# A change to a kernel

A Trainium2 kernel in Tile. Each change is traced through the code before it is run; then its result is given, and at the end why.

## The inputs

From the reference program:

~~~python
kernel_name = 'mk_gnn_ffn_d2_gnn_r8_b6f683'
~~~

The reference program's inputs, by name, type and shape:

~~~text
x: float32 [6250, 256]
src: int32 [106250]
dst: int32 [106250]
edge_attr_256: float32 [106250, 256]
edge_weight: float32 [106250]
node_vec1: float32 [6250, 1]
L0_gnn_W1: float32 [256, 128]
L0_gnn_b1: float32 [128]
L0_gnn_W2: float32 [128, 256]
L0_gnn_b2: float32 [256]
L0_ffn_router_w1: float32 [256, 128]
L0_ffn_router_b1: float32 [128]
L0_ffn_router_w2: float32 [128, 6]
L0_ffn_router_b2: float32 [6]
L0_ffn_expert_w1: float32 [6, 256, 256]
L0_ffn_expert_b1: float32 [6, 256]
L0_ffn_expert_w2: float32 [6, 256, 256]
L0_ffn_expert_b2: float32 [6, 256]
L0_ffn_expert_w3: float32 [6, 256, 256]
L0_ffn_expert_b3: float32 [6, 256]
L1_gnn_W_dense: float32 [256, 256]
L1_gnn_b_dense: float32 [256]
L1_gnn_W_edge: float32 [256, 256]
L1_gnn_b_edge: float32 [256]
L1_gnn_W_out: float32 [256, 256]
L1_gnn_b_out: float32 [256]
L1_ffn_gamma: float32 [256]
L1_ffn_beta: float32 [256]
L1_ffn_Wr: float32 [256, 8]
L1_ffn_br: float32 [8]
L1_ffn_W1: float32 [8, 256, 512]
L1_ffn_b1: float32 [8, 512]
L1_ffn_W2: float32 [8, 512, 256]
L1_ffn_b2: float32 [8, 256]
~~~

## The kernel

This version passes the check below. Parts that the changes do not touch are left out, as marked.

~~~python
from contextlib import ExitStack
import concourse.bass as bass
import concourse.tile as tile
from concourse import mybir
from concourse.masks import make_identity
F32 = mybir.dt.float32
FR = mybir.dt.float32r
BF = mybir.dt.bfloat16
I32 = mybir.dt.int32
AF = mybir.ActivationFunctionType
OP = mybir.AluOpType
AX = mybir.AxisListType
P = 128
N = 6250
D = 256
HID = 128
E = 106250
NT = 831
NTF = 830
TAIL = E - NTF * P
NB = 49
LASTN = N - (NB - 1) * P
W = 96
GN = [384] * 15 + [256, 234]
NG = len(GN)
GS = [sum(GN[:g]) for g in range(NG)]
GB = [(n + P - 1) // P for n in GN]
NBM = 3
GM = NBM * P
SG = [list(range(0, 3)), list(range(3, 7)), list(range(7, 11)), list(range(11, 15)), [15, 16]]
YC = 4
NYC = (NT + YC - 1) // YC
LN2 = 0.6931471805599453
EPS = 1e-5
BASE = [min(max(int(round((P * t + P / 2) / 17.0 - W / 2)), 0), N - W) for t in range(NT)]
BANK = [max(g for g in range(NG) if GS[g] <= b) for b in BASE]
OFF = [BASE[t] - GS[BANK[t]] for t in range(NT)]
TEND = [max(t for t in range(NT) if BANK[t] == g) for g in range(NG)]
SGI = [i for i, gs in enumerate(SG) for g in gs]
SGB = [sum(GB[g] for g in s) for s in SG]
SGM = [(2 * sum(GN[g] for g in s) + 8 * (P - 1)) // P for s in SG]
SGBM, SGMM = max(SGB), max(SGM)
W1C = 2 * 512 + 4
def blocks(g):
    return [(i, min(P, GN[g] - i * P)) for i in range(GB[g])]
class Kern:
    def __init__(self, ctx, tc, I, O, dbg=None):
        self.ctx, self.tc, self.nc, self.I, self.O = ctx, tc, tc.nc, I, O
        self.dbg = dbg or {}
    def pool(self, stack, name, bufs=1, psum=False):
        if psum:
            return stack.enter_context(self.tc.tile_pool(name=name, bufs=bufs, space=bass.MemoryType.PSUM))
        return stack.enter_context(self.tc.tile_pool(name=name, bufs=bufs))
    def mm3(self, out, ah, al, bh, bl, start, stop):
        mm = self.nc.tensor.matmul
        mm(out, ah, bh, start=start, stop=False, skip_group_check=True)
        mm(out, ah, bl, start=False, stop=False, skip_group_check=True)
        mm(out, al, bh, start=False, stop=stop, skip_group_check=True)
    def split(self, hi, lo, src, eng="v"):
        nc = self.nc
        if eng == "v":
            nc.vector.tensor_copy(hi, src)
        else:
            nc.scalar.copy(hi, src)
        nc.vector.tensor_tensor(lo, src, hi, op=OP.subtract)
    def bcast(self, pool, name, ap, n, eng=None):
        t = pool.tile([P, n], F32, name=name)
        (eng or self.nc.sync).dma_start(t, bass.AP(tensor=ap.tensor, offset=ap.offset, ap=[[0, P], [1, n]]))
        return t
    def bias_rows(self, pool, tmp, name, ap, n):
        nc = self.nc
        b = self.bcast(tmp, "bias_f", ap, n)
        out = pool.tile([P, n], BF, name=name)
        hi = tmp.tile([P, n], BF, name="bias_hi")
        r1 = tmp.tile([P, n], F32, name="bias_r1")
        mid = tmp.tile([P, n], BF, name="bias_mid")
        r2 = tmp.tile([P, n], F32, name="bias_r2")
# ... lines 78 to 86 left out
    def mish_tables(self, tmp):
        nc = self.nc
        nc.scalar.activation(tmp, tmp, AF.Exp)
        nc.scalar.activation(tmp, tmp, AF.Square, bias=1.0)
        nc.scalar.activation(tmp, tmp, AF.Ln, bias=1.0)
        nc.scalar.activation(tmp, tmp, AF.Exp, scale=-1.0, bias=self.ln2)
    def setup(self):
        nc, I, ctx = self.nc, self.I, self.ctx
        c = self.const = self.pool(ctx, "const")
        self.dram = ctx.enter_context(self.tc.tile_pool(name="dram", bufs=1, space=bass.MemoryType.DRAM))
        d = self.dram
        self.t_sup = d.tile([N, HID], F32, name="t_sup")
        self.t_h = d.tile([N, HID], F32, name="t_h")
        self.t_nxd = d.tile([N, D], F32, name="t_nxd")
        self.t_x2 = d.tile([N, D], F32, name="t_x2")
        self.t_x3 = d.tile([N, D], F32, name="t_x3")
        self.t_xe = [d.tile([m * P, D], F32, name=f"t_xe{i}") for i, m in enumerate(SGM)]
        self.t_ye = [d.tile([m * P, D], F32, name=f"t_ye{i}") for i, m in enumerate(SGM)]
        self.t_y = [d.tile([P, YC * D], F32, name=f"t_y{j}") for j in range(NYC)]
        self.src = c.tile([P, NT], I32, name="src")
        self.wgt = c.tile([P, NT], F32, name="wgt")
        self.rel = c.tile([P, NT], F32, name="rel")
# ... lines 109 to 112 left out
        self.iota = c.tile([P, P], F32, name="iota")
        nc.gpsimd.iota(self.iota, pattern=[[1, P]], base=0, channel_multiplier=0,
                       allow_small_or_imprecise_dtypes=True)
        self.ident = c.tile([P, P], F32, name="ident")
        make_identity(nc, self.ident)
        self.nident = c.tile([P, P], F32, name="nident")
        self.ones_b = c.tile([P, P], BF, name="ones_b")
        nc.vector.memset(self.ones_b, 1.0)
        self.zero_b = c.tile([P, 512], BF, name="zero_b")
        nc.vector.memset(self.zero_b, 0.0)
        self.ln2 = c.tile([P, 1], F32, name="ln2")
        nc.vector.memset(self.ln2, LN2)
        self.sq8 = c.tile([P, 1], F32, name="sq8")
        nc.vector.memset(self.sq8, 0.125 ** 0.5)
        self.rank = c.tile([P, 8], F32, name="rank")
        for i in range(8):
            nc.vector.memset(self.rank[:, i:i + 1], 8.0 - i)
    def edge_tables(self, tmp):
        nc, I = self.nc, self.I
        dst = tmp.tile([P, NT], I32, name="dst_i")
        base = tmp.tile([P, NT], I32, name="base_i")
        dstf = tmp.tile([P, NT], F32, name="dst_f")
        basef = tmp.tile([P, NT], F32, name="base_f")
# ... lines 136 to 147 left out
        bad = tmp.tile([P, NT], F32, name="bad")
        self.badp = self.const.tile([P, 2], F32, name="badp")
        self.ysum = self.const.tile([P, NYC], F32, name="ysum")
# ... lines 151 to 155 left out
    def rstd(self, pool, out, var):
# ... lines 157 to 159 left out
        v = pool.tile(sh, F32, name="rs_v")[:m, :n]
        i = pool.tile(sh, I32, name="rs_i")[:m, :n]
        t = pool.tile(sh, F32, name="rs_t")[:m, :n]
# ... lines 163 to 165 left out
        for _ in range(3):
# ... lines 167 to 169 left out
    def layernorm(self, pool, xn, x, nb):
        nc = self.nc
        st6 = pool.tile([P, 4, 6], F32, name="ln_st")
        mv = pool.tile([P, 4, 2], F32, name="ln_mv")
        rs = pool.tile([P, 4], F32, name="ln_rs")
        for b in range(nb):
            nc.vector.bn_stats(st6[:, b], x[:, b])
            nc.vector.bn_aggr(mv[:, b], st6[:, b])
        self.rstd(pool, rs[:, :nb], mv[:, :nb, 1])
        for b in range(nb):
            nc.vector.tensor_scalar(xn[:, b], x[:, b], mv[:, b, 0:1], rs[:, b:b + 1], op0=OP.subtract, op1=OP.mult)
    def act_set(self, i):
        nc = self.nc
        nc.scalar.add_instruction(mybir.InstLoadActFuncSet(
            name=nc.get_next_instruction_name(), act_func_set_id=i, ins=[], outs=[],
            engine=mybir.EngineType.Activation))
    def support(self, st, zpool):
# ... lines 187 to 189 left out
        w1 = p1.tile([P, 2, HID], F32, name="sw1")
        nc.sync.dma_start(w1, I["L0_gnn_W1"].rearrange("(k p) n -> p k n", p=P))
        cm = p1.tile([P, P], F32, name="cm")
        nc.vector.memset(cm, 1.0 / D)
        pc = zpool.tile([P, YC, D], F32, name="z")
# ... lines 195 to 200 left out
        for j in range(nch):
# ... lines 202 to 204 left out
            xs = p3.tile([P, 4, D], F32, name="sx")
            xt = p3.tile([P, 2, 4 * P], F32, name="sxt")
# ... lines 207 to 211 left out
            st6 = p3.tile([P, 4, 6], F32, name="st6")
            mv = p3.tile([P, 4, 2], F32, name="mv")
            rs = p3.tile([P, 4], F32, name="rs")
            ps = zpool.tile([P, YC, D], F32, name="z")
# ... lines 216 to 225 left out
            so = p3.tile([P, 4, HID], F32, name="so")
# ... lines 227 to 232 left out
    def gather(self, pool, name, table, t, out=None):
        nc = self.nc
        g = out if out is not None else pool.tile([P, HID], F32, name=name)
        nc.gpsimd.indirect_dma_start(out=g, out_offset=None, in_=table,
                                     in_offset=bass.IndirectOffsetOnAxis(ap=self.src[:, t:t + 1], axis=0))
        return g
    def select(self, pool, t, weighted):
        nc = self.nc
        s = pool.tile([P, W], F32, name="sel")
        if weighted:
            nc.vector.tensor_scalar(s, self.iota[:, :W], self.rel[:, t:t + 1], self.wgt[:, t:t + 1],
                                    op0=OP.is_equal, op1=OP.mult)
        else:
            nc.vector.tensor_scalar(s, self.iota[:, :W], self.rel[:, t:t + 1], None, op0=OP.is_equal)
        return s
    def y_gen(self, st, zpool):
        nc, I = self.nc, self.I
        yp1 = self.pool(st, "y1")
        with ExitStack() as s2:
            tmp = self.pool(s2, "ytmp")
            be = self.bias_rows(yp1, tmp, "be", I["L1_gnn_b_edge"], D)
            wf = tmp.tile([P, 2, D], F32, name="wef")
            nc.scalar.dma_start(wf, I["WeT"].rearrange("(k p) n -> p k n", p=P))
            wh = yp1.tile([P, 2, D], FR, name="weh")
            wl = yp1.tile([P, 2, D], FR, name="wel")
# ... lines 258 to 262 left out
        ld, sp, zt, et = {}, {}, {}, {}
        CH = YC * P
        def load(j2):
            e0 = j2 * 2 * CH
            n = min(2 * CH, E - e0)
            if n <= 0:
                return
            t = pl.tile([P, 2, 2 * CH], F32, name="ea")
            if n < 2 * CH:
                nc.gpsimd.memset(t[:, :, n:], 0.0)
            nc.sync.dma_start(t[:, :, :n], I["eaT"][:, e0:e0 + n].rearrange("(k p) n -> p k n", p=P))
            ld[j2] = t
        def split(j):
            if j >= NYC:
                return
            h = ps.tile([P, 2, CH], FR, name="eah")
            l = ps.tile([P, 2, CH], FR, name="eal")
            s = ld[j // 2][:, :, (j % 2) * CH:(j % 2 + 1) * CH]
            self.split(h, l, s)
            sp[j] = (h, l)
        def tiles(j):
            return min(YC, NT - j * YC)
# ... lines 285 to 291 left out
        for j in range(NYC + 2):
            if j < NYC:
# ... lines 294 to 297 left out
                z = zt[j] = zpool.tile([P, YC, D], F32, name="z")
# ... lines 299 to 305 left out
                e = et[j] = pe.tile([P, YC, D], F32, name="e")
# ... lines 307 to 311 left out
            if 1 <= j <= NYC:
                n1 = tiles(j - 1)
                o = po.tile([P, YC, D], F32, name="yo")
# ... lines 315 to 318 left out
    def phase1(self):
        nc, I = self.nc, self.I
        with ExitStack() as st:
# ... lines 322 to 335 left out
            b1 = hp.tile([P, 1], F32, name="b1")
            nc.sync.dma_start(b1, I["L0_gnn_b1"].rearrange("(p o) -> p o", o=1))
            total = NYC * 3052.0
            state = dict(spent=0.0, y=y, side=[])
            def on_group(g, ps, tail):
                tl, gen = self.h_group(g, ps, tail, hp, tpool, b1)
                state["side"].append(gen)
                return tl
            def bg(t):
                for gen in list(state["side"]):
                    if next(gen, None) is None:
                        state["side"].remove(gen)
                if t % 40 == 20:
                    next(w0, None)
                while state["spent"] < total * (t + 1) / NT:
                    v = next(y, None)
                    if v is None:
                        state["spent"] = 1e30
                        break
                    state["spent"] += v
# ... lines 356 to 363 left out
    def edge_pass(self, gp, sp, apool, table, on_group, bg):
        nc = self.nc
        LA, LS = 12, 12
        gt, se = {}, {}
        for t in range(LA):
            gt[t] = self.gather(gp, "gt", table, t)
        for t in range(LS):
            se[t] = self.select(sp, t, True)
        ps = None
        tail = None
        for t in range(NT):
            if t + LA < NT:
                gt[t + LA] = self.gather(gp, "gt", table, t + LA)
            if t + LS < NT:
                se[t + LS] = self.select(sp, t + LS, True)
            g = BANK[t]
            if t == 0 or BANK[t - 1] != g:
                ps = apool.tile([P, 512], F32, name="agg")
                nc.tensor.matmul(ps, self.zero_b[:, :P], self.zero_b, start=True, stop=True, skip_group_check=True)
            nc.tensor.matmul(ps[:, OFF[t]:OFF[t] + W], gt.pop(t), se.pop(t), start=False, stop=True,
                             skip_group_check=True)
            if t == TEND[g]:
                tail = on_group(g, ps, tail)
            bg(t)
    def evict(self, pool, out, ps, tail, n):
        nc = self.nc
        if tail is not None:
            nc.vector.tensor_tensor(out[:, :W], ps[:, :W], tail, op=OP.add)
            nc.scalar.copy(out[:, W:n], ps[:, W:n])
        else:
            nc.scalar.copy(out[:, :n], ps[:, :n])
    def h_group(self, g, ps, tail, hp, tpool, b1):
# ... lines 396 to 398 left out
        hT = hp.tile([P, GM], F32, name="hT")
        if tail is not None:
            nc.vector.tensor_tensor(hT[:, :W], ps[:, :W], tail, op=OP.add)
            nc.scalar.activation(hT[:, W:n], ps[:, W:n], AF.Relu, bias=b1)
            nc.scalar.activation(hT[:, :W], hT[:, :W], AF.Relu, bias=b1)
        else:
            nc.scalar.activation(hT[:, :n], ps[:, :n], AF.Relu, bias=b1)
        tl = None
        if g < NG - 1:
            tl = hp.tile([P, W], F32, name="tail")
            nc.vector.tensor_copy(tl, ps[:, GN[g]:GN[g] + W])
        def rest():
            yield 0
            pt = tpool.tile([P, 4, P], F32, name="pt")
# ... lines 413 to 415 left out
            hs = hp.tile([P, NBM, P], F32, name="hs")
            nf = n // P
            nc.scalar.copy(hs[:, :nf], pt[:, :nf])
            nc.sync.dma_start(self.t_h[GS[g]:GS[g] + nf * P].rearrange("(b p) d -> p b d", p=P), hs[:, :nf])
            if n % P:
                m = n % P
                nc.scalar.copy(hs[:m, nf], pt[:m, nf])
                nc.sync.dma_start(self.t_h[GS[g] + nf * P:GS[g] + n], hs[:m, nf])
            yield 0
        return tl, rest()
    def rows(self, table, g):
        n0, n = GS[g], GN[g]
        nf = n // P
        r = [(table[n0:n0 + nf * P].rearrange("(b p) d -> p b d", p=P), slice(0, P), slice(0, nf))]
        if n % P:
            r.append((table[n0 + nf * P:n0 + n][:, None, :], slice(0, n % P), slice(nf, nf + 1)))
        return r
    def load_rows(self, t, table, g, eng=None):
        eng = eng or self.nc.sync
        if GN[g] % P:
            self.nc.vector.memset(t[:, GN[g] // P], 0.0)
        for ap, p, b in self.rows(table, g):
            eng.dma_start(t[p, b], ap)
    def store_rows(self, table, t, g, eng=None):
        for ap, p, b in self.rows(table, g):
            (eng or self.nc.sync).dma_start(ap, t[p, b])
    def top2(self, pool, wf, l, nb, ne, soft, sel=None):
        nc = self.nc
        v = nc.vector
        def new(name, n=ne):
            return pool.tile([P, NBM, 8], F32, name=name)[:, :nb, :n]
        def bc(a):
            return a.to_broadcast([P, nb, ne])
        mx, lp, eq, oh1, oh2, l2, m2 = (new("t_mx", 1), new("t_lp"), new("t_eq"), new("t_o1"), new("t_o2"),
                                        new("t_l2"), new("t_m2", 1))
        if sel is not None:
            oh1, oh2 = sel[:2]
        rank = self.rank[:, None, :ne].to_broadcast([P, nb, ne])
        v.tensor_reduce(mx, l, axis=AX.X, op=OP.max)
        v.tensor_tensor(lp, l, bc(mx), op=OP.subtract)
        if soft:
            v.tensor_scalar(lp, lp, -87.3, None, op0=OP.max)
        def first_max(oh, x, m):
            v.tensor_reduce(m, x, axis=AX.X, op=OP.max)
            v.tensor_tensor(eq, x, bc(m), op=OP.is_equal)
            v.tensor_tensor(eq, eq, rank, op=OP.mult)
            v.tensor_reduce(mx, eq, axis=AX.X, op=OP.max)
            v.tensor_tensor(oh, eq, bc(mx), op=OP.is_equal)
        first_max(oh1, lp, m2)
        v.scalar_tensor_tensor(l2, oh1, -3e38, lp, op0=OP.mult, op1=OP.min)
        first_max(oh2, l2, m2)
        w1, w2 = sel[2:] if sel is not None else (new("t_w1", 1), new("t_w2", 1))
        if soft:
            p, s = new("t_p"), new("t_s", 1)
            nc.scalar.activation(p, lp, AF.Exp)
            v.tensor_reduce(s, p, axis=AX.X, op=OP.add)
            v.reciprocal(s, s)
            v.tensor_tensor(p, p, bc(s), op=OP.mult)
            v.tensor_tensor(l2, oh2, oh1, op=OP.subtract)
            v.tensor_tensor(l2, l2, p, op=OP.mult)
            v.tensor_reduce(w2, l2, axis=AX.X, op=OP.add)
            nc.scalar.activation(w2, w2, AF.Exp)
            v.tensor_scalar(w1, w2, 1.0, None, op0=OP.add)
            v.reciprocal(w1, w1)
            v.tensor_tensor(w2, w2, w1, op=OP.mult)
        else:
            nc.scalar.activation(w1, m2, AF.Tanh, scale=-0.5)
            v.tensor_scalar(w2, w1, -0.5, 0.5, op0=OP.mult, op1=OP.add)
            v.tensor_scalar(w1, w1, 0.5, 0.5, op0=OP.mult, op1=OP.add)
        if sel is not None:
            return
        v.tensor_tensor(oh1, oh1, bc(w1), op=OP.mult)
        v.tensor_tensor(oh2, oh2, bc(w2), op=OP.mult)
        v.tensor_tensor(wf, oh1, oh2, op=OP.add)
    def weights0(self, wp, stage):
        nc, I = self.nc, self.I
        self.w0 = {}
        for e in range(6):
            for li, nm in enumerate(("L0_ffn_expert_w1", "L0_ffn_expert_w2", "L0_ffn_expert_w3")):
                f = stage.tile([P, 2, D], F32, name="w0f")
                nc.sync.dma_start(f, I[nm][e].rearrange("(k p) n -> p k n", p=P))
                h = wp.tile([P, 2, D], FR, name=f"w0h_{e}_{li}")
                l = wp.tile([P, 2, D], FR, name=f"w0l_{e}_{li}")
                self.split(h, l, f)
                self.w0[e, li] = (h, l)
                yield
    def phase2(self, general=False):
        nc, I = self.nc, self.I
        with ExitStack() as st:
            apool = self.pool(st, "aps2", bufs=2, psum=True)
            hps = self.pool(st, "hps", bufs=3, psum=True)
            ops = self.pool(st, "ops", bufs=2, psum=True)
            tps = self.pool(st, "tps2", bufs=1, psum=True)
            c = self.pool(st, "c2")
            with ExitStack() as s2:
# ... lines 511 to 513 left out
                rf = tmp.tile([P, 2, HID], F32, name="rw1f")
                nc.sync.dma_start(rf, I["L0_ffn_router_w1"].rearrange("(k p) n -> p k n", p=P))
                rwh = c.tile([P, 2, HID], FR, name="rw1h")
                rwl = c.tile([P, 2, HID], FR, name="rw1l")
                self.split(rwh, rwl, rf)
            w2 = c.tile([P, D], F32, name="gw2")
            nc.sync.dma_start(w2, I["L0_gnn_W2"])
            rw2 = c.tile([P, 6], F32, name="rw2")
            nc.sync.dma_start(rw2, I["L0_ffn_router_w2"])
            rb1 = c.tile([P, 1], F32, name="rb1")
# ... lines 524 to 526 left out
            for li, nm in enumerate(("L0_ffn_expert_b1", "L0_ffn_expert_b2")):
                t = c.tile([P, 6, 2], F32, name=f"eb{li}")
                nc.sync.dma_start(t, I[nm].rearrange("e (m p) -> p e m", p=P))
                eb.append(t)
            b3 = c.tile([32, D], F32, name="b3")
            nc.vector.memset(b3, 0.0)
            nc.sync.dma_start(b3[:6], I["L0_ffn_expert_b3"])
            wd = c.tile([P, 2, D], F32, name="wd")
            nc.sync.dma_start(wd, I["WdT"].rearrange("(k p) n -> p k n", p=P))
            wfs = []
            for i in range(2):
                t = c.tile([P, 4, 32], F32, name=f"wf{i}")
                nc.vector.memset(t, 0.0)
                wfs.append(t)
            gp = self.pool(st, "g2", bufs=16)
            sp = self.pool(st, "s2", bufs=16)
            p1 = self.pool(st, "p2a", bufs=1)
            p2 = self.pool(st, "p2b", bufs=2)
            p3 = self.pool(st, "p2c", bufs=3)
            S = {}
            def on_group(g, ps, tail):
                nb = len(blocks(g))
                if not general:
                    bg.catch_up(g - 1)
                aT = p2.tile([P, GM], F32, name="a2T")
                self.evict(p2, aT, ps, tail, nb * P)
                tl = None
                if g < NG - 1:
                    tl = p2.tile([P, W], F32, name="tail")
                    nc.vector.tensor_copy(tl, ps[:, GN[g]:GN[g] + W])
                xr = p3.tile([P, NBM, D], F32, name="xr")
                self.load_rows(xr, I["x"], g)
                S[g] = dict(aT=aT, x=xr, nb=nb)
                queue.append(g)
                return tl
            def pre(g):
# ... lines 563 to 566 left out
                for b0 in range(0, nb, 2):
                    o = ops.tile([P, 2, D], F32, name="o")
                    for b in range(b0, min(b0 + 2, nb)):
                        nc.tensor.matmul(o[:, b - b0], self.ones_b, b2, start=True, stop=False, skip_group_check=True)
                        nc.tensor.matmul(o[:, b - b0], s["aT"][:, b * P:(b + 1) * P], w2, start=False, stop=True,
                                         skip_group_check=True)
                    m = min(2, nb - b0)
                    nc.vector.tensor_tensor(x[:, b0:b0 + m], x[:, b0:b0 + m], o[:, :m], op=OP.add)
                    yield 1082
                xn = p1.tile([P, NBM, D], F32, name="xn")
# ... lines 577 to 580 left out
                xh = s["xh"] = p2.tile([P, 2, GM], FR, name="xh")
                xl = s["xl"] = p2.tile([P, 2, GM], FR, name="xl")
                for k in range(2):
                    tp = tps.tile([P, 512], F32, name="tp")
# ... lines 585 to 590 left out
                o = ops.tile([P, 2, D], F32, name="o").rearrange("p a b -> p (a b)")
                for k in range(2):
                    self.mm3(o[:, :n], rwh[:, k], rwl[:, k], xh[:, k, :n], xl[:, k, :n], k == 0, k == 1)
                rh = p1.tile([P, GM], F32, name="rh")
# ... lines 595 to 597 left out
                o = ops.tile([P, 2, D], F32, name="o").rearrange("p a b -> p (a b)")[:, :4 * 6] \
# ... lines 599 to 601 left out
                lg = p1.tile([P, 4, 6], F32, name="lg")
# ... lines 603 to 610 left out
                tp = tps.tile([P, 512], F32, name="tp")
                for b in range(nb):
                    nc.tensor.transpose(tp[:32, b * P:(b + 1) * P], wf[:, b], self.ident)
                wT = p1.tile([32, GM], F32, name="wT")
                nc.scalar.copy(wT[:, :n], tp[:32, :n])
                yield 654
                for b0 in range(0, nb, 2):
                    o = ops.tile([P, 2, D], F32, name="o")
# ... lines 619 to 623 left out
            def hidden(g, e, li, ih, il):
# ... lines 625 to 627 left out
                hf = p2.tile([P, 2, GM], F32, name="hf")
                hh = p3.tile([P, 2, GM], FR, name="hh")
                hl = p3.tile([P, 2, GM], FR, name="hl")
                for m in range(2):
                    ps = hps.tile([P, 512], F32, name="hps")
                    ms = slice(m * P, (m + 1) * P)
                    for i, (a, b) in enumerate(((wh, ih), (wl, ih), (wh, il))):
                        for k in range(2):
                            nc.tensor.matmul(ps[:, :n], a[:, k, ms], b[:, k, :n], start=(i == 0 and k == 0),
                                             stop=(i == 2 and k == 1), skip_group_check=True)
                    for t in (hh, hf):
                        nc.scalar.activation(t[:, m, :n], ps[:, :n], AF.Relu, bias=eb[li][:, e, m:m + 1])
# ... lines 640 to 642 left out
            def last(g, e):
                s = S[g]
                nb, x, wf = s["nb"], s["x"], s["wf"]
                hh, hl = s.pop((e, 1))
                wh, wl = self.w0[e, 2]
                for b0 in range(0, nb, 2):
                    o = ops.tile([P, 2, D], F32, name="o")
                    for b in range(b0, min(b0 + 2, nb)):
                        for k in range(2):
                            sl = slice(b * P, (b + 1) * P)
                            self.mm3(o[:, b - b0], hh[:, k, sl], hl[:, k, sl], wh[:, k], wl[:, k], k == 0, k == 1)
                    for b in range(b0, min(b0 + 2, nb)):
                        nc.vector.scalar_tensor_tensor(x[:, b], o[:, b - b0], wf[:, b, e:e + 1], x[:, b],
                                                       op0=OP.mult, op1=OP.add)
                    yield 1308
            def experts(g):
# ... lines 659 to 667 left out
                for li, e in seq:
                    if li == 0:
                        yield from hidden(g, e, 0, s["xh"], s["xl"])
                    elif li == 1:
                        yield from hidden(g, e, 1, *s.pop((e, 0)))
                    else:
                        yield from last(g, e)
            def post(g):
# ... lines 676 to 678 left out
                self.store_rows(self.t_x2, x, g)
                xn = p1.tile([P, NBM, D], F32, name="xn")
# ... lines 681 to 684 left out
                xT = p1.tile([P, 2, GM], F32, name="x2T")
                for k in range(2):
                    tp = tps.tile([P, 512], F32, name="tp")
# ... lines 688 to 691 left out
                z = p1.tile([P, NBM, D], F32, name="zd")
                for b0 in range(0, nb, 2):
                    o = ops.tile([P, 2, D], F32, name="o")
                    m = min(2, nb - b0)
                    for b in range(b0, b0 + m):
                        nc.tensor.matmul(o[:, b - b0], self.ones_b, bd, start=True, stop=False, skip_group_check=True)
# ... lines 698 to 702 left out
                e = p1.tile([P, NBM, D], F32, name="ed")
                nc.vector.tensor_scalar(e[:, :nb], z[:, :nb], 20.0, None, op0=OP.min)
                self.mish_tables(e[:, :nb])
                xd = p1.tile([P, NBM, D], F32, name="xd")
                nc.vector.scalar_tensor_tensor(xd[:, :nb], e[:, :nb], -1.0, z[:, :nb], op0=OP.add, op1=OP.mult)
                self.store_rows(self.t_nxd, xd, g)
                del S[g]
            queue = []
            if general:
                self.general_pass(st, apool, self.t_h, on_group, (pre, experts, post))
                return
            bg = Background(queue, pre, experts, post, 47000.0 / 51, 8)
            zero = c.tile([P, 4 * D], F32, name="zero_f")
            nc.vector.memset(zero, 0.0)
            fill = [(i, j) for i in range(len(SG)) for j in range(0, SGM[i], 4)]
            def tick(t):
                bg.tick(t)
                if t % 20 == 10 and fill:
                    i, j = fill.pop(0)
                    n = min(4, SGM[i] - j)
                    nc.sync.dma_start(self.t_xe[i][j * P:(j + n) * P].rearrange("(p a) d -> p (a d)", p=P),
                                      zero[:, :n * D])
            self.edge_pass(gp, sp, apool, self.t_h, on_group, tick)
            assert not fill
            bg.finish()
    def weights1(self, c, tmp):
        nc, I = self.nc, self.I
        self.fb2 = self.bias_rows(c, tmp, "fb2", I["L1_ffn_b2"].rearrange("e d -> (e d)"), 8 * D)
        w1 = self.fw1 = c.tile([P, 8, W1C], F32, name="fw1")
        w2 = self.fw2 = c.tile([P, 8, 4 * D], F32, name="fw2")
        def load():
            for e in range(8):
                nc.sync.dma_start(w1[:, e, :1024].rearrange("p (k n) -> p k n", k=2),
                                  I["L1_ffn_W1"][e].rearrange("(k p) n -> p k n", p=P))
                nc.sync.dma_start(w1[:, e, 1024:], I["L1_ffn_b1"][e].rearrange("(m p) -> p m", p=P))
                yield
                nc.sync.dma_start(w2[:, e].rearrange("p (k n) -> p k n", k=4),
                                  I["L1_ffn_W2"][e].rearrange("(k p) n -> p k n", p=P))
                yield
        return load()
    def phase3(self, general=False):
        nc, I = self.nc, self.I
        v = nc.vector
        ET = mybir.EngineType
        with ExitStack() as st:
            apool = self.pool(st, "aps3", bufs=3, psum=True)
            hps = self.pool(st, "hps3", bufs=2, psum=True)
            ops = self.pool(st, "ops3", bufs=2, psum=True)
            tps = self.pool(st, "tps3", bufs=1, psum=True)
            c = self.pool(st, "c3")
            with ExitStack() as s2:
                tmp = self.pool(s2, "c3tmp")
                bo = self.bias_rows(c, tmp, "bor", I["L1_gnn_b_out"], D)
            wo = c.tile([P, 2, D], F32, name="wo")
# ... lines 757 to 759 left out
            wr = c.tile([P, 2, 8], F32, name="wr")
            nc.sync.dma_start(wr, I["L1_ffn_Wr"].rearrange("(k p) n -> p k n", p=P))
            br = self.bcast(c, "br", I["L1_ffn_br"], 8)
            with ExitStack() as s2:
                wload = self.weights1(c, self.pool(s2, "c3tmp2"))
            pcol = c.tile([P, 1], F32, name="pcol")
            nc.gpsimd.iota(pcol, pattern=[[0, 1]], base=0, channel_multiplier=1, allow_small_or_imprecise_dtypes=True)
            lower = c.tile([P, P], BF, name="lower")
            v.tensor_scalar(lower, self.iota, pcol, None, op0=OP.is_gt)
            rowm = c.tile([P, 1], F32, name="rowm")
            v.tensor_scalar(rowm, pcol, float(LASTN), None, op0=OP.is_lt)
            if not general:
                gp = self.pool(st, "g3", bufs=4)
                yp = self.pool(st, "y3", bufs=3)
                mp = self.pool(st, "m3", bufs=2)
# ... lines 775 to 780 left out
            S = {}
            self.act_set(10)
            def on_group(g, ps, tail):
                nb = len(blocks(g))
                n = nb * P
                if not general:
                    bg.catch_up(g - 1)
                rT = p1.tile([P, 2, GM], F32, name="rT")
                tl = p2.tile([P, 2, W], F32, name="tail3") if g < NG - 1 else None
                for k in range(2):
                    self.evict(p2, rT[:, k], ps[k], None if tail is None else tail[:, k], n)
                    if tl is not None:
                        v.tensor_copy(tl[:, k], ps[k][:, GN[g]:GN[g] + W])
                x = p2.tile([P, NBM, D], F32, name="x3")
                self.load_rows(x, self.t_x2, g)
                S[g] = dict(rT=rT, x=x, nb=nb)
                if not general:
                    bg.add(g)
                return tl
            def wait(n):
                for _ in range(n):
                    yield
            def pre(g):
# ... lines 804 to 806 left out
                z = p1.tile([P, NBM, D], F32, name="zo")
                q = p1.tile([P, NBM, D], F32, name="qo")
                for b0 in range(0, nb, 2):
                    o = ops.tile([P, 2, D], F32, name="o")
# ... lines 811 to 828 left out
                xn = xp.tile([P, NBM, D], F32, name="xn3")
# ... lines 830 to 833 left out
                xT = p1.tile([P, 2, GM], F32, name="x3T")
                for k in range(2):
                    tp = tps.tile([P, 512], F32, name="tp")
# ... lines 837 to 841 left out
                o = ops.tile([P, 2, D], F32, name="o").rearrange("p a b -> p (a b)")[:, :NBM * 8] \
# ... lines 843 to 846 left out
                lg = p1.tile([P, NBM, 8], F32, name="lg3")
                v.tensor_tensor(lg[:, :nb], o[:, :nb], br[:, None, :].to_broadcast([P, nb, 8]), op=OP.add)
                i = SGI[g]
                if g == SG[i][0]:
                    t = S["sg", i] = {nm: sgp.tile([P, SGBM, 8], F32, name="sg_" + nm) for nm in ("o1", "o2", "rk")}
                    t["w1"] = sgp.tile([P, SGBM, 1], F32, name="sg_w1")
                    t["w2"] = sgp.tile([P, SGBM, 1], F32, name="sg_w2")
                    t["n"] = sgp.tile([P, 8], F32, name="sg_n")
# ... lines 855 to 863 left out
                mk = p2.tile([P, NBM, 8], BF, name="mk")
# ... lines 865 to 868 left out
                o = ops.tile([P, 2, D], F32, name="o").rearrange("p a b -> p (a b)")[:, :(NBM + 1) * 8] \
# ... lines 870 to 879 left out
            def dispatch(i):
                t = S["sg", i]
                nb = t["nb"]
                ni = p1.tile([P, 8], I32, name="d_ni")
                tl = p1.tile([P, 8], F32, name="d_tl")
                cm = p1.tile([P, 8], F32, name="d_cm")
                c2 = p1.tile([P, 8], F32, name="d_c2")
# ... lines 887 to 901 left out
                for nm in ("o1", "o2"):
                    o = t[nm][:, :nb]
                    v.tensor_tensor(o, o, rk, op=OP.mult)
                    f = p1.tile([P, SGBM, 1], F32, name="d_f" + nm)
                    v.tensor_reduce(f[:, :nb], o, axis=AX.X, op=OP.add)
                    s = sgp.tile([P, SGBM], I32, name="d_s" + nm)
# ... lines 908 to 910 left out
                ef = p1.tile([P, SGMM], F32, name="d_ef")
# ... lines 912 to 916 left out
                te = t["te"] = sgp.tile([P, SGMM], I32, name="d_te")
# ... lines 918 to 930 left out
            def slot_load(i, j):
                xe = p3.tile([P, D], F32, name="xe")
                nc.sync.dma_start(xe, self.t_xe[i][j * P:(j + 1) * P])
                return dict(i=i, j=j, xe=xe)
            def slot_turn(s):
                i, j = s["i"], s["j"]
                t = S["sg", i]
                e = s["e"] = nc.values_load(t["te"][0:1, j:j + 1], engines={ET.PE, ET.DVE}, min_val=0, max_val=7)
                wc = s["wc"] = p2.tile([P, W1C], F32, name="wc")
                v.tensor_copy(wc, self.fw1.rearrange("p e n -> p (e n)")[:, bass.ds(e * W1C, W1C)])
                tp = tps.tile([P, 512], F32, name="tp")
                for k in range(2):
                    nc.tensor.transpose(tp[:, k * P:(k + 1) * P], s["xe"][:, k * P:(k + 1) * P], self.ident)
                s["xT"] = p2.tile([P, D], F32, name="xeT")
                nc.scalar.copy(s["xT"], tp[:, :D])
            def slot_up(s):
                wc, xT = s["wc"], s["xT"]
                ps = hps.tile([P, 4, P], F32, name="hps3")
                h = s["h"] = p2.tile([P, 4, P], F32, name="h3")
                for m in range(4):
                    for k in range(2):
                        a = k * 512 + m * P
                        nc.tensor.matmul(ps[:, m], wc[:, a:a + P], xT[:, k * P:(k + 1) * P], start=(k == 0),
                                         stop=(k == 1))
                for m in range(4):
                    nc.scalar.activation(h[:, m], ps[:, m], AF.Gelu, bias=wc[:, 1024 + m:1025 + m])
            def slot_down(s):
                i, j, e, h = s["i"], s["j"], s["e"], s["h"]
                o = ops.tile([P, 2, D], F32, name="o")[:, 0]
                nc.tensor.matmul(o, self.ones_b, self.fb2[:, bass.ds(e * D, D)], start=True, stop=False,
                                 skip_group_check=True)
                w2 = self.fw2.rearrange("p e n -> p (e n)")
                for m in range(4):
                    nc.tensor.matmul(o, h[:, m], w2[:, bass.ds(e * (4 * D) + m * D, D)], start=False, stop=(m == 3),
                                     skip_group_check=True)
                y = p3.tile([P, D], F32, name="ye")
                v.tensor_copy(y, o)
                nc.sync.dma_start(self.t_ye[i][j * P:(j + 1) * P], y)
            slot = (slot_load, slot_turn, slot_up, slot_down)
            def combine(i):
# ... lines 971 to 973 left out
                for g in SG[i]:
                    for b, m in blocks(g):
                        n0 = GS[g] + b * P
                        x = p3.tile([P, D], F32, name="cx")
                        nc.sync.dma_start(x[:m], self.t_x3[n0:n0 + m])
                        for k in range(2):
                            y = p3.tile([P, D], F32, name=f"cy{k}")
                            nc.gpsimd.indirect_dma_start(
                                out=y[:m], out_offset=None, in_=self.t_ye[i],
                                in_offset=bass.IndirectOffsetOnAxis(ap=t["sl"][k][:m, j:j + 1], axis=0))
                            v.scalar_tensor_tensor(x[:m], y[:m], t["w1" if k == 0 else "w2"][:m, j], x[:m],
                                                   op0=OP.mult, op1=OP.add)
                        nc.sync.dma_start(self.O["out"][n0:n0 + m], x[:m])
                        j += 1
                        yield
            if general:
                for _ in wload:
                    pass
                def finish(g):
                    i = SGI[g]
                    if g == SG[i][-1]:
                        yield from dispatch(i)
                        for j in range(SGM[i]):
                            s = slot_load(i, j)
                            for f in slot[1:]:
                                f(s)
                        yield from combine(i)
                self.general_msgs(st, apool, ops, on_group, (pre, finish))
                return
            bg = Experts(pre, dispatch, slot, combine)
            LA, LS, LY = 3, 12, 2
            gt, se, yt, mt = {}, {}, {}, {}
            def tiles(j):
                return min(YC, NT - j * YC)
            def gath(j):
                if j >= NYC:
                    return
                g4 = gt[j] = gp.tile([P, YC, D], F32, name="g4")
                for i in range(tiles(j)):
                    self.gather(None, None, self.t_nxd, j * YC + i, out=g4[:, i])
            def yload(j):
                if j >= NYC:
                    return
                y = yt[j] = yp.tile([P, YC, D], F32, name="yt")
                n = tiles(j)
                nc.sync.dma_start(y[:, :n], self.t_y[j][:, :n * D].rearrange("p (a b) -> p a b", b=D))
            def msg(j):
                if j >= NYC:
                    return
                n = tiles(j)
                g4, y = gt.pop(j), yt.pop(j)
                nc.vector.tensor_tensor(y[:, :n], g4[:, :n], y[:, :n], op=OP.add)
                m = mt[j] = mp.tile([P, YC, D], F32, name="msg")
                nc.scalar.activation(m[:, :n], y[:, :n], AF.Relu, scale=-1.0)
# ... lines 1028 to 1031 left out
            for t in range(LS):
                se[t] = self.select(sp, t, False)
            msg(0)
            ps = tail = None
            for t in range(NT):
# ... lines 1037 to 1041 left out
                if t + LS < NT:
                    se[t + LS] = self.select(sp, t + LS, False)
                g = BANK[t]
                if t == 0 or BANK[t - 1] != g:
                    ps = [apool.tile([P, 512], F32, name="agg3") for _ in range(2)]
                    nb = len(blocks(g))
                    xd = p1.tile([P, NBM, D], F32, name="xdg")
                    self.load_rows(xd, self.t_nxd, g)
                    for k in range(2):
                        nc.tensor.matmul(ps[k], self.zero_b[:, :P], self.zero_b, start=True, stop=True,
                                         skip_group_check=True)
                        for b in range(nb):
                            nc.tensor.matmul(ps[k][:, b * P:(b + 1) * P], xd[:, b, k * P:(k + 1) * P], self.nident,
                                             start=False, stop=True, skip_group_check=True)
                s = se.pop(t)
                for k in range(2):
                    nc.tensor.matmul(ps[k][:, OFF[t]:OFF[t] + W], mt[j][:, t % YC, k * P:(k + 1) * P], s, start=False,
                                     stop=True, skip_group_check=True)
                if t == TEND[g]:
                    tail = on_group(g, ps, tail)
                bg.tick(t)
                if t % 8 == 4:
                    next(wload, None)
            bg.finish()
    def bad_flag(self):
        nc = self.nc
        with ExitStack() as st:
            tmp = self.pool(st, "bf")
            ps = self.pool(st, "bfps", psum=True)
            ok = tmp.tile([P, NYC], F32, name="ok")
            b = tmp.tile([P, 2], F32, name="b")
            nc.vector.tensor_scalar(ok, self.ysum, 2.0 ** 60, None, op0=OP.is_lt)
            nc.vector.tensor_reduce(b[:, 0:1], ok, axis=AX.X, op=OP.add)
            nc.vector.tensor_scalar(b[:, 0:1], b[:, 0:1], -1.0, float(NYC), op0=OP.mult, op1=OP.add)
            nc.vector.tensor_tensor(b[:, 0:1], b[:, 0:1], self.badp[:, 0:1], op=OP.add)
            nc.vector.tensor_tensor(b[:, 0:1], b[:, 0:1], self.badp[:, 1:2], op=OP.add)
            nc.vector.tensor_scalar(b[:, 0:1], b[:, 0:1], 0.0, None, op0=OP.is_gt)
            o = ps.tile([P, 512], F32, name="bfo")
            ones = tmp.tile([P, P], F32, name="bf1")
            nc.vector.memset(ones, 1.0)
            nc.tensor.matmul(o[:, 0:1], ones, b[:, 0:1], start=True, stop=True)
            self.flag = self.const.tile([P, 1], I32, name="flag")
            nc.vector.tensor_copy(self.flag, o[:, 0:1])
        return nc.values_load(self.flag[0:1, 0:1], min_val=0, max_val=P)
    def general_tables(self, pool, i, last):
        nc, I = self.nc, self.I
        n = NT - NYC * YC + YC if last else YC
        t = {}
        for nm, dt in (("src", I32), ("dst", I32), ("w", F32)):
            v = t[nm] = pool.tile([P, YC], dt, name="gn_" + nm)
            if not last:
                nc.sync.dma_start(v, I[nm + "_m"][:, bass.ds(i * YC, YC)])
            else:
                nc.vector.memset(v, -1 if nm == "dst" else 0)
                nc.sync.dma_start(v[:, :n - 1], I[nm + "_m"][:, (NYC - 1) * YC:NTF])
                nc.sync.dma_start(v[:TAIL, n - 1:n], I[nm + "_t"])
        d = t["d"] = pool.tile([P, YC], F32, name="gn_d")
        nc.vector.tensor_copy(d, t["dst"])
        return t, n
    def general_chunks(self, body):
        with self.tc.For_i(0, NYC - 1, 1) as i:
            body(i, False)
        body(0, True)
    def general_sel(self, pool, t, k, g, n, weighted):
        nc = self.nc
        s = pool.tile([P, 512], F32, name="gn_s")
        if weighted:
            nc.vector.tensor_scalar(s[:, :n], self.iota_g[:, :n], t["d"][:, k:k + 1], t["w"][:, k:k + 1],
                                    op0=OP.is_equal, op1=OP.mult)
        else:
            nc.vector.tensor_scalar(s[:, :n], self.iota_g[:, :n], t["d"][:, k:k + 1], None, op0=OP.is_equal)
        return s
    def general_iota(self, g):
        nc = self.nc
        nc.gpsimd.iota(self.iota_g, pattern=[[1, 512]], base=GS[g], channel_multiplier=0,
                       allow_small_or_imprecise_dtypes=True)
    def general_pass(self, st, apool, table, on_group, rest):
        nc = self.nc
        pool = self.pool(st, "gn", bufs=2)
        self.iota_g = self.pool(st, "gni").tile([P, 512], F32, name="iota_g")
        for g in range(NG):
            n = len(blocks(g)) * P
            ps = apool.tile([P, 512], F32, name="agg")
            nc.tensor.matmul(ps, self.zero_b[:, :P], self.zero_b, start=True, stop=True, skip_group_check=True)
            self.general_iota(g)
            def body(i, last):
                t, m = self.general_tables(pool, i, last)
                for k in range(m):
                    x = pool.tile([P, HID], F32, name="gn_x")
                    nc.gpsimd.indirect_dma_start(
                        out=x, out_offset=None, in_=table,
                        in_offset=bass.IndirectOffsetOnAxis(ap=t["src"][:, k:k + 1], axis=0))
                    s = self.general_sel(pool, t, k, g, n, True)
                    nc.tensor.matmul(ps[:, :n], x, s[:, :n], start=False, stop=True, skip_group_check=True)
            self.general_chunks(body)
            r = on_group(g, ps, None)
            for f in rest:
                for _ in f(g):
                    pass
            if isinstance(r, tuple):
                for _ in r[1]:
                    pass
    def general_msgs(self, st, apool, ops, on_group, rest):
# ... lines 1145 to 1147 left out
        self.iota_g = p1.tile([P, 512], F32, name="iota_g")
        with ExitStack() as s2:
            be = self.bias_rows(p1, self.pool(s2, "gntmp"), "gbe", I["L1_gnn_b_edge"], D)
        we = p1.tile([P, 2, D], F32, name="gwe")
        nc.sync.dma_start(we, I["WeT"].rearrange("(k p) n -> p k n", p=P))
        CH = YC * P
        for g in range(NG):
            nb = len(blocks(g))
            n = nb * P
            ps = [apool.tile([P, 512], F32, name="agg3") for _ in range(2)]
            xd = p1.tile([P, NBM, D], F32, name="gxd")
# ... lines 1159 to 1166 left out
            def body(i, last):
                t, m = self.general_tables(pool, i, last)
                ea = p1.tile([P, 2, CH], F32, name="gn_ea")
# ... lines 1170 to 1175 left out
                z = p1.tile([P, YC, D], F32, name="gn_z")
                for b0 in range(0, m, 2):
                    o = ops.tile([P, 2, D], F32, name="o")
# ... lines 1179 to 1185 left out
                e = p1.tile([P, YC, D], F32, name="gn_e")
# ... lines 1187 to 1190 left out
                for k in range(m):
                    x = pool.tile([P, D], F32, name="gn_x2")
# ... lines 1193 to 1196 left out
                    mg = pool.tile([P, D], F32, name="gn_m")
# ... lines 1198 to 1208 left out
    def general(self):
        nc = self.nc
        self.act_set(6)
        with ExitStack() as st:
# ... lines 1213 to 1215 left out
            b1 = hp.tile([P, 1], F32, name="b1")
# ... lines 1217 to 1225 left out
class Experts:
    def __init__(self, pre, dispatch, slot, combine):
        self.pre, self.dispatch, self.combine = pre, dispatch, combine
        self.load, self.turn, self.up, self.down = slot
        self.front, self.slots = [], []
        self.pipe = [None] * 4
        self.part = 0
        self.credit = 0.0
    def add(self, g):
        i = SGI[g]
        self.front.append((g, self.pre(g)))
        if g == SG[i][-1]:
            self.front.append((g, self.dispatch(i)))
            self.front.append((g, self.ready(i)))
    def ready(self, i):
        for _ in range(self.delay):
            yield
        self.slots += [(i, j) for j in range(SGM[i])]
        if i + 1 < len(SG):
            self.rate = min(3.0 * len(self.slots) / (TEND[SG[i + 1][-1]] - TEND[SG[i][-1]]), self.top)
        yield
    def step(self):
        while self.front:
            try:
                next(self.front[0][1])
                return True
            except StopIteration:
                self.front.pop(0)
        return False
    def catch_up(self, g):
        while self.front and self.front[0][0] <= g:
            if not self.step():
                break
# ... lines 1259 to 1278 left out
    rate, top, delay = 0.6, 0.8, 20
    def tick(self, t):
        self.step()
        self.credit += self.rate
        if self.credit >= 1.0:
            self.credit -= 1.0
            if not self.slot():
                self.credit = 0.0
    def finish(self):
        while self.step() or self.slot():
            self.slot()
class Background:
    def __init__(self, queue, pre, experts, post, rate, head):
        self.queue, self.rate, self.head = queue, rate, head
        self.pre, self.experts, self.post = pre, experts, post
        self.credit = 0.0
        self.gen = self.stream()
        self.ready = -1
# ... lines 1297 to 1322 left out
    def catch_up(self, g):
        while self.ready < g:
            v = next(self.gen)
            self.credit -= v
    def tick(self, t):
        self.credit += self.rate
        while self.credit > 0:
            v = next(self.gen, None)
            if v is None:
                self.credit = min(self.credit, self.rate)
                return
            self.credit -= v
    def finish(self):
        for v in self.gen:
            if v is None:
                break
# ... lines 1339 to 1355 left out
    def put(name, v):
        a[name] = np.ascontiguousarray(v)
# ... lines 1358 to 1374 left out
def kernel(**inputs):
# ... lines 1376 to 1380 left out
    I = {k: nc.dram_tensor(k, v.shape, mybir.dt.from_np(v.dtype), kind="ExternalInput").ap()
         for k, v in arrays.items()}
    O = {"out": nc.dram_tensor("out", (N, D), F32, kind="ExternalOutput").ap()}
# ... lines 1384 to 1388 left out
~~~

## The check

Each version is built for the chip and then run in the instruction-level simulator with its race detector on. The run must end, and the outputs must be finite and agree with the reference within bounds. A version can fail by a data race, a semaphore race, a deadlock, NaN or inf, wrong values, a read of memory that it has not written, or a refusal by the build. The simulator fills memory that was never written with NaN and refuses most reads of bytes that still belong to an earlier tile. Tile gives a tile its slot at its first write; tiles of one tag take their slots in the order in which the code first writes them, while other ready work may be reordered; a deadlock over slots is found when the kernel is built. The race detector takes semaphore waits and drains, with what follows from them, as order. Queue order serves between TensorE's matmuls and transposes, except in the row-tile case below; on another engine it does not order a compute instruction's write after an earlier compute instruction's read, whatever the distance. It also counts as data races, when nothing orders them, two engines on one PSUM bank and 32-partition quadrant, reads included; two matmuls from different row tiles of one tiling mode into one bank and quadrant; and two Pool instructions in which different Q7 cores both read or both write the same 16 partitions, the cores being counted from each operand's start partition. A wait on an engine's compute instruction covers its earlier compute instructions. Most reads of SBUF or PSUM bytes last written under another tensor's name are refused, padding included.

## Change 1, to the kernel above

~~~diff
--- before.py
+++ after.py
@@ -438,7 +438,8 @@
             eng.dma_start(t[p, b], ap)
     def store_rows(self, table, t, g, eng=None):
         for ap, p, b in self.rows(table, g):
-            (eng or self.nc.sync).dma_start(ap, t[p, b])
+            w = (eng or self.nc.sync).dma_start(ap, t[p, b])
+        return w
     def top2(self, pool, wf, l, nb, ne, soft, sel=None):
         nc = self.nc
         v = nc.vector
@@ -544,6 +545,9 @@
             p2 = self.pool(st, "p2b", bufs=2)
             p3 = self.pool(st, "p2c", bufs=3)
             S = {}
+            zero = c.tile([P, 4 * D], F32, name="zero_f")
+            nc.vector.memset(zero, 0.0)
+            fill = [] if general else [(i, j) for i in range(len(SG)) for j in range(0, SGM[i], 4)]
             def on_group(g, ps, tail):
                 nb = len(blocks(g))
                 if not general:
@@ -676,7 +680,12 @@
                 s = S[g]
                 nb, x = s["nb"], s["x"]
                 n = nb * P
-                self.store_rows(self.t_x2, x, g)
+                w = self.store_rows(self.t_x2, x, g)
+                with self.tc.issue_after(w.ins):
+                    for i, j in [fill.pop(0) for _ in range(min(3, len(fill)))]:
+                        r = min(4, SGM[i] - j)
+                        nc.sync.dma_start(self.t_xe[i][j * P:(j + r) * P].rearrange("(p a) d -> p (a d)", p=P),
+                                          zero[:, :r * D])
                 xn = p1.tile([P, NBM, D], F32, name="xn")
                 self.layernorm(p1, xn, x, nb)
                 yield 0
@@ -712,18 +721,7 @@
                 self.general_pass(st, apool, self.t_h, on_group, (pre, experts, post))
                 return
             bg = Background(queue, pre, experts, post, 47000.0 / 51, 8)
-            zero = c.tile([P, 4 * D], F32, name="zero_f")
-            nc.vector.memset(zero, 0.0)
-            fill = [(i, j) for i in range(len(SG)) for j in range(0, SGM[i], 4)]
-            def tick(t):
-                bg.tick(t)
-                if t % 20 == 10 and fill:
-                    i, j = fill.pop(0)
-                    n = min(4, SGM[i] - j)
-                    nc.sync.dma_start(self.t_xe[i][j * P:(j + n) * P].rearrange("(p a) d -> p (a d)", p=P),
-                                      zero[:, :n * D])
-            self.edge_pass(gp, sp, apool, self.t_h, on_group, tick)
-            assert not fill
+            self.edge_pass(gp, sp, apool, self.t_h, on_group, bg.tick)
             bg.finish()
     def weights1(self, c, tmp):
         nc, I = self.nc, self.I
@@ -1016,7 +1014,7 @@
                     return
                 y = yt[j] = yp.tile([P, YC, D], F32, name="yt")
                 n = tiles(j)
-                nc.sync.dma_start(y[:, :n], self.t_y[j][:, :n * D].rearrange("p (a b) -> p a b", b=D))
+                yt["w"] = nc.sync.dma_start(y[:, :n], self.t_y[j][:, :n * D].rearrange("p (a b) -> p a b", b=D))
             def msg(j):
                 if j >= NYC:
                     return
@@ -1060,8 +1058,9 @@
                 if t == TEND[g]:
                     tail = on_group(g, ps, tail)
                 bg.tick(t)
-                if t % 8 == 4:
-                    next(wload, None)
+                if t % 4 == 0:
+                    with self.tc.issue_after(yt["w"].ins):
+                        next(wload, None)
             bg.finish()
     def bad_flag(self):
         nc = self.nc
~~~

### Trace

1. The hunks in order.
 - `store_rows` now keeps the last DMA in `w` and returns it.
 - In phase2, `zero_f` (pool `c2`, [128, 1024] F32, 4096 bytes), its memset and the list `fill` move above `on_group`. `fill` is empty when `general` is true.
 - `post` takes up to three `fill` entries per group and issues their DMAs on sync inside `issue_after(w.ins)`.
 - The old `tick` and `assert not fill` go, and `edge_pass` gets `bg.tick`.
 - `yload` stores its DMA under `yt["w"]`.
 - The phase3 loop steps `wload` at `t % 4 == 0` instead of `t % 8 == 4`, inside `issue_after(yt["w"].ins)`.

2. `store_rows`: can `w` be unbound? `rows` always starts its list with the full-block entry and adds a second when `n % P` is nonzero. For g=0, n=384, there is one entry. For g=16, n=234, nf=1, m=106, there are two, and `w` is the second. The loop runs at least once, so `w` is bound. In `post`, `eng` is None, so `w` is on the SP queue, and so are the fills. The second call, for `t_nxd`, drops the result.

3. Are all the fills issued now that the assert is gone? The SGM values:
 - Group set 0 has 1152 rows: (2304+1016)//128 = 3320//128 = 25.
 - Sets 1 to 3 have 1536 rows each: 4088//128 = 31.
 - Set 4 has 490 rows: 1996//128 = 15.

 Chunks of four give 7 + 8·3 + 4 = 35. `post` takes three at a time: g=0 takes entries 0 to 2, g=5 takes 15 to 17, g=10 takes 30 to 32, g=11 takes the last 2, and g=12 to 16 take none. Seventeen calls could take 51. `min(3, len(fill))` is evaluated once before the pops, so no pop meets an empty list. The body of `stream` is left out. `t_x2` and `t_nxd` are stored only by `post`, and phase3 loads both for every group, so `post` must run for all 17.

4. Do the ranges cover each `t_xe[i]`? For i=0, j=24, r = min(4, 1): rows 3072 to 3199, source `zero[:, :256]`. With r=4, 512 rows are viewed as "(p a) d -> p (a d)", [128, 1024], against `zero[:, :1024]`. For i=1, j=28, r=3: 384 rows against 768 columns. Set 4 ends with j=12, r=3. The shapes agree and every row of every buffer is named once.

5. Do the fills land before the dispatch scatter into `t_xe`? The scatter is in phase3 `dispatch` (its lines are partly left out), traced after `bg.finish()` of phase2. `t_xe` are tiles of the DRAM pool, so the write-after-write is tracked and gets a semaphore. `issue_after` adds only an order edge on SP and replaces no data edge: a fill shares no bytes with the `t_x2` store. The Trainium skill's DMA page says that queue order does not order two DMAs' data, and nothing here relies on that.

6. `zero_f`: who writes it before the first read? `nc.vector.memset(zero, 0.0)` covers all 1024 columns, traced before any `post`. The fills read it under that name. The name `zero` is not rebound in the printed code. Its lifetime ends with `c2`, after `bg.finish()`.

7. Do the new locals in `post` clobber anything? They are `w`, `i`, `j`, `r`. The old fill's `n` would have hit `n = nb * P`, but the new name is `r`, so `n` survives. The printed rest of `post` uses `k`, `b0`, `m`, `b`, `o`, `z`, `e`, `xd`. Lines 681 to 684, 688 to 691 and 698 to 702 are left out; a clash there cannot be seen.

8. Space. In the normal path the same 4096 bytes sit in the same pool. The general path gains 4096 bytes. There, `g2` (16·512) and `s2` (16·384), 14336 bytes, hold no tiles. `general_pass` holds two buffers of `gn_x` 512, `gn_s` 2048 and small tables, plus `iota_g` 2048, about 7.5 KiB. With 4 KiB more for `zero_f`, this stays below the normal path's 14 KiB plus `zero_f`, as far as phase2's own pools show. The pools in `general` are partly left out.

9. General mode in `post`: `fill` is [], so the `issue_after` block is empty and adds no edge. Nothing was filled in that mode before either, since the old list came after the `return`.

10. Does `yt["w"]` exist at t=0? Preamble lines 1028 to 1031 are left out, but `msg(0)` runs before the loop and does `yt.pop(j)` for j=0. That key is put there only by `yload(0)`, which now sets "w" too. Every pop uses an integer key, so "w" is never taken. For j >= NYC=208, `yload` returns early and the old "w" stays valid.

11. The `wload` schedule. The generator has 16 yields (w1, w2 for eight experts). Steps come at t=0, 4, 8, ..., 60. t=0 loads w1 and b1 of e=0; t=28 loads w2 of e=3; t=60 loads w2 of e=7. The first reader is `slot_turn`, after set 0 ends near 1152·17/128 = 153, plus a delay of 20. All writes of `fw1` and `fw2` are traced before that read, so the reads get data edges. From t=64 on, `next(wload, None)` gives None and the block is empty.

12. Can the new edge close a cycle? At t=4k a weight load follows the latest `yload`, which may wait for one of three `y3` slots. That slot is freed by `msg` (DVE add, ACT Relu), which needs `m3` slots freed by the agg matmuls, which need `select` tiles, gathers and `apool` banks. Up to t=60 the banks involved are g=0 and g=1 (384 nodes are about 51 tiles), and `on_group(0)` evicts to `rT` and loads `x3`. None of these reads `fw1` or `fw2`, and no expert slot exists before t of about 170. `fw1` and `fw2` are single tiles of `c3` with no previous holder of their tag. So the load hangs on the message chain, and up to t=60 no data or slot dependency makes the message chain hang on the load.

13. Does running a generator inside the `with` leak the context? `next` returns at the `yield`, then the block exits. The DMAs traced are on `nc.sync`, the same engine as `yt["w"]`, which is the case that `issue_after` describes. `.ins` on a DMA's return value is unseen elsewhere in the printed code; it fits an instruction wrapper, and `issue_after` takes the instruction.

14. Removed `tick`: `bg.tick(t)` has the same signature and is passed as a bound method. No wait or semaphore went with the old wrapper. `bg` is assigned before `edge_pass` calls `on_group`, whose `bg.catch_up` needs it.

15. Weighing. Coverage, names, shapes, slots and ordering all close. The riskiest new access is the fill write to `t_xe` from `post`. It is closed by the count of 35 entries against three per group over 17 groups, and by the tracked DRAM tile. Some doubt remains over unprinted lines of `post` and over the exact form that `issue_after` wants. The forecast is a pass.

Verdict before the run: it passes the check (chance of passing: 88 in 100).

### Result

The version passed the check.

## Why change 1 passed

A near version read memory that it had not written, or went out of bounds:

~~~text
RuntimeError: Attempt to read data for sbuf tensor x2T_17872 (id: 3312) accessed memory that's potentially conflicting with
  - ea_15238 (line 270, 
~~~

From that version to this one:

~~~diff
--- before.py
+++ after.py
@@ -684,7 +684,7 @@
                 with self.tc.issue_after(w.ins):
                     for i, j in [fill.pop(0) for _ in range(min(3, len(fill)))]:
-                        n = min(4, SGM[i] - j)
-                        nc.sync.dma_start(self.t_xe[i][j * P:(j + n) * P].rearrange("(p a) d -> p (a d)", p=P),
-                                          zero[:, :n * D])
+                        r = min(4, SGM[i] - j)
+                        nc.sync.dma_start(self.t_xe[i][j * P:(j + r) * P].rearrange("(p a) d -> p (a d)", p=P),
+                                          zero[:, :r * D])
                 xn = p1.tile([P, NBM, D], F32, name="xn")
                 self.layernorm(p1, xn, x, nb)
~~~

The place most easily broken is the local scope of `post`. It sets `n = nb * P` before the fill, and its fill loop runs inside the same generator. In the kernel before the change, `n = min(4, SGM[i] - j)` was local to the nested `tick`, so it could not touch that value. In `post` the same line would rebind it. For g=0 the fill entries are (0, 0), (0, 4) and (0, 8), so `n` would drop from 384 to 4. `r = min(4, SGM[i] - j)` keeps it at 384.

The near version shows what the name prevents. Its only differing lines use `n`, and the run refused a read of `x2T`, whose bytes still belonged to `ea` of `y_gen`. `xT` is that tile. The lines that fill and read it are left out. Likely its copies stopped at column `n`, while its matmuls read blocks of 128 columns. The deciding rules are Python's function scope, from the code, and the checker's refusal of bytes last written under another tensor's name, from the message.

The rest holds by count: 35 fill entries, three per `post` over 17 groups, all issued by g=11. The DRAM tiles `t_xe` carry the data dependency. The weight loads make 16 steps, t=0 to t=60, and are traced before the first `slot_turn`.

On a chip. No chip run of this version is shown, and a pass in the simulator leaves that open.

The trace in hindsight. The forecast was right. Step 7 decided it: it asked whether the fill's locals clobber `n = nb * P` and closed that on the name `r`, which is exactly where the near version failed. The last step ranked the `t_xe` writes as the riskiest access, above the rebinding. Steps 7 and 15 left a clash in unprinted lines of `post` open; the run shows none that matters to the check. The pass also settles that `.ins` and `issue_after` accept what is given, and that the edge after `yt["w"]` makes no build deadlock. Step 5 rested on a partly left-out `dispatch`, step 10 on the left-out phase3 preamble, and step 8 on partly left-out pools of `general`; whether the check's inputs run the general path is not shown.

To carry over. When a block moves from a nested function into a longer one, list every name it assigns and look for later uses of those names in the new scope, above all sizes that bound a tile's writes.
